# A change to a kernel

A Trainium2 kernel in raw Bass. Each change is traced through the code before it is run; then its result is given, and at the end why.

## The inputs

From the reference program:

~~~python
kernel_name = 'mk_gnn_resnorm_d2_gnn_r8_f70c3b'
~~~

The reference program's inputs, by name, type and shape:

~~~text
x: float32 [1250, 512]
src: int32 [21250]
dst: int32 [21250]
node_vec1: float32 [1250, 1]
L0_gnn_W1: float32 [512, 1024]
L0_gnn_b1: float32 [1024]
L0_gnn_W2: float32 [1024, 512]
L0_gnn_b2: float32 [512]
L0_gnn_eps: float32 [1]
L1_gnn_f_w1: float32 [64, 16]
L1_gnn_f_b1: float32 [16]
L1_gnn_f_w2: float32 [16, 16]
L1_gnn_f_b2: float32 [16]
L1_gnn_s1_w: float32 [4, 16, 512]
L1_gnn_s1_b: float32 [4, 512]
L1_gnn_b1_w: float32 [4, 16, 512]
L1_gnn_b1_b: float32 [4, 512]
L1_gnn_wq: float32 [4, 512, 512]
L1_gnn_bq: float32 [4, 512]
L1_gnn_wk: float32 [4, 512, 512]
L1_gnn_bk: float32 [4, 512]
L1_gnn_wv: float32 [4, 512, 512]
L1_gnn_bv: float32 [4, 512]
L1_gnn_wo: float32 [4, 512, 512]
L1_gnn_bo: float32 [4, 512]
L1_gnn_s2_w: float32 [4, 16, 512]
L1_gnn_s2_b: float32 [4, 512]
L1_gnn_b2_w: float32 [4, 16, 512]
L1_gnn_b2_b: float32 [4, 512]
L1_gnn_m_w1: float32 [4, 512, 512]
L1_gnn_m_b1: float32 [4, 512]
L1_gnn_m_w2: float32 [4, 512, 512]
L1_gnn_m_b2: float32 [4, 512]
~~~

## The kernel

This version passes the check below. Parts that the changes do not touch are left out, as marked.

~~~python
from contextlib import ExitStack
import numpy as np
import concourse.bass as bass
from concourse import mybir
ALU = mybir.AluOpType
ACT = mybir.ActivationFunctionType
AX = mybir.AxisListType
F32 = mybir.dt.float32
F32R = mybir.dt.float32r
BF16 = mybir.dt.bfloat16
F16 = mybir.dt.float16
I32 = mybir.dt.int32
P = 128
N = 1250
D = 512
E = 21250
H1 = 1024
L = 4
H = 4
KD = D // P
NT = -(-N // P)
# ... lines 22 to 28 stand in the diff
EPS = 1e-5
BANK = 512
ROUND = 12582912.0
TWO_PI = (6.28125, 0.0019353071693331003, 1.0253131677018246e-11)
GROUPS = [(0, 512), (512, 512), (1024, N - 1024)]
TILES_OF = [range(0, 4), range(4, 8), range(8, NT)]
NG = NT // 2
UNITS = [(g, h, s) for g in range(NG) for h in range(H) for s in range(2)]
# ... lines 37 to 49 stand in the diff
    for i in range(NT + 1 + late):
        if i < NT:
            jobs.append((product, i, 0))
        if norm0 and 1 <= i <= NT:
            jobs.append(("N0", i - 1, 0))
        if i >= 1 + late:
            jobs += [("FS", i - 1 - late, 0), ("FB", i - 1 - late, 0)]
        if i == 4:
            jobs.append(("W", weights, 0))
        if i >= 3 + late:
            jobs.append(("T", i - 3 - late, 0))
    jobs += [(dense, m, 0) for m in range(KD)]
# ... lines 62 to 70 stand in the diff
    for t in range(2, NT):
        jobs.insert(jobs.index(("WO", t - 2, 0)), ("OS", t, 0))
    return after(jobs, ("M1", 1, 1), ("W", "M2", 0))
def qkv_jobs(product, norm0=False):
    jobs = turned_and_dense(product, "Q", "Q", norm0)
    jobs = after(jobs, ("Q", 1, 1), ("W", "K", 0))
    jobs += [("K", m, g) for g in range(3) for m in range(KD)]
    jobs = after(jobs, ("K", KD - 1, 1), ("W", "V", 0))
    jobs += [("V", t, 0) for t in range(NT)]
    for gh in range(2):
        jobs = after(jobs, ("V", 2 + gh, 0), ("QP", gh, 0))
# ... lines 82 to 84 left out
class Counts:
    def __init__(self, jobs, before=None):
        self.jobs, self.products, self.before = jobs, [], before
        first = before.next_bank if before else 0
        self.made, self.act_out, self.dve_out, self.bank = {}, {}, {}, {}
        made, act, dve = before.end if before else (0, 0, 0)
        for kind, a, b in jobs:
# ... lines 92 to 102 left out
        self.end = (made, act, dve)
# ... lines 104 to 112 left out
        self.made, self.act, self.dve, self.block = made, act, dve, block
def gnn_kernel(nc, x_in, src, dst, noise, W1, b1, W2, b2, eps0, f_w1, f_b1, f_w2, f_b2, s1_w, s1_b,
               b1_w, b1_b, wq, bq, wk, bk, wv, bv, wo, bo, s2_w, s2_b, b2_w, b2_b, m_w1, m_b1,
               m_w2, m_b2, out):
    l0 = Counts(l0_jobs())
    qkv0 = Counts(qkv_jobs("Y", norm0=True), l0)
    wo_m1 = Counts(wo_m1_jobs())
    m2_qkv = Counts(qkv_jobs("M2"), wo_m1)
    m2_last = Counts(m2_last_jobs(), wo_m1)
# ... lines 122 to 134 left out
    last = now(L - 1)
# ... lines 136 to 145 left out
    with ExitStack() as ctx:
        def sb(name, shape, dt=F32):
            return ctx.enter_context(nc.sbuf_tensor(name, shape, dt))
        def sem(name):
            return ctx.enter_context(nc.semaphore(name))
        ident = sb("ident", [P, P])
        ones = sb("ones", [P, P])
        rep = sb("rep", [P, P])
        stat6 = sb("stat6", [P, NT, 6])
        mv = sb("mv", [P, NT, 2])
        rstd = sb("rstd", [P, NT])
# ... lines 157 to 159 left out
        edge = sb("edge", [ET, 2, NEP])
        eps1 = sb("eps1", [P, 1])
        table = sb("table", [1, 3, NT], I32)
        col_bias = sb("col_bias", [P, 3, KD])
        l0_bias = sb("l0_bias", [P, H1 // P])
        f_bias = sb("f_bias", [16, 2])
        SLAB = [("x", 20480), ("cond", 5120), ("q", 20480), ("kh", 40960), ("v", 20480), ("yp", 40960), ("q_parts", 4096),
                ("w", 32768), ("y", 6144), ("film", 4096), ("film_raw", 4096), ("row_bias", 6144)]
        base = -(-nc.sbuf_base // 32) * 32
# ... lines 169 to 173 left out
        def at(part, plus, name, shape, dt=F32):
            return nc.alloc_sbuf_tensor_at(name, shape, dt, offset=offset[part] + plus)
        x = at("x", 0, "x", [P, NT, D])
        cond = at("cond", 0, "cond", [96, N], F32R)
        q = at("q", 0, "q", [P, KD, N])
        kh = at("kh", 0, "kh", [P, 2, KD, NP], F32R)
# ... lines 180 to 185 left out
        w = at("w", 0, "w", [P, 2, 2, KD, D], F32R)
        w_raw = at("w", 0, "w_raw", [P, 2, 2, KD, D])
        s = at("w", 16384, "s", [P, 2, NP])
        y = at("y", 0, "y", [P, 3, D])
        film = at("film", 0, "film", [96, 2 * D], F32R)
        film_raw = at("film_raw", 0, "film_raw_t", [96, 2 * D])
# ... lines 192 to 217 stand in the diff
        idx_in, x_in_s, small_in, noise_in = sem("idx_in"), sem("x_loaded"), sem("small_in"), sem("noise_in")
        w1_in, w2_in, b2_in = sem("w1_in"), sem("w2_in"), sem("b2_in")
# ... lines 220 to 228 stand in the diff
            sem("stats_made"), sem("mean_var_ready"), sem("rstd_ready"), sem("ve"), sem("bias_added"))
        l0_twice, l0_ready = sem("x_twice"), sem("l0_normed")
        mask_ln, mask_dve, mask_ready, mask_saved = sem("mask_ln"), sem("mask_dve"), sem("mask_ready"), [sem(f"mask_saved_{n}") for n in range(2)]
        mask_in = [sem(f"mask_in_{n}") for n in range(5)]
        padded, tails_clear = sem("padding_cleared"), sem("tails_clear")
        w_in = [sem("w_in_first"), sem("w_in_second")]
        w_high, w_ready = sem("w_high"), sem("w_ready")
        bqk_in, mb1_in, film_in = sem("bq_bk_in"), sem("m_b1_in"), sem("film_in")
        bv_in, bo_in, mb2_in = sem("bv_in"), sem("bo_in"), sem("m_b2_in")
        film_hi, film_ready = sem("film_high"), sem("film_ready")
        q_high, q_ready = sem("q_high"), sem("q_ready")
        o_high, o_ready = sem("o_high"), sem("o_ready")
        h_high, h_ready = sem("h_high"), sem("h_ready")
        scored, masked, negm_s, exp_done = sem("scored"), sem("masked"), sem("neg_max"), sem("exp_done")
        den_s, rep_ready = sem("denominator"), sem("reciprocal_spread")
        turned, pT_out, summed, head_out = sem("turned"), sem("weights_out"), sem("summed"), sem("head_out")
        x1_saved, x1_in, added, y_out, out_s = sem("x1_saved"), sem("x1_in"), sem("x1_added"), sem("y_out"), sem("out_written")
        passed = sem("passed_waits")
        block = ctx.enter_context(nc.Block())
        @block.sync
        def _(sp):
            for a, ind in enumerate((src, dst)):
# ... lines 251 to 257 stand in the diff
            sp.dma_start(f_bias[:, 1:2], f_b2.rearrange("(p o) -> p o", o=1)).then_inc(small_in, 16)
            sp.dma_start(eps1[:], eps0.rearrange("(o n) -> o n", o=1).broadcast_to([P, 1])).then_inc(small_in, 16)
            sp.dma_start(l0_bias[:], b1.rearrange("(m p) -> p m", p=P), allow_slow_non_contiguous=True).then_inc(small_in, 16)
            sp.dma_start(x[:, 0:NT - 1, :], x_in[0:(NT - 1) * P].rearrange("(t p) d -> p t d", p=P)).then_inc(x_in_s, 16)
            sp.dma_start(x[0:rows(NT - 1), NT - 1, :], x_in[(NT - 1) * P:N]).then_inc(x_in_s, 16)
# ... lines 263 to 278 left out
            load_col(0, bq, 0, bqk_in)
            load_col(1, bk, 0, bqk_in)
            load_col(2, m_b1, 0, mb1_in)
            load_row(0, bv, 0, bv_in)
            load_row(1, bo, 0, bo_in)
# ... lines 284 to 289 stand in the diff
            load_w("Q", wq, 0)
            sp.wait_ge(l0_twice, 2 * NT)
            load_row(2, m_b2, 0, mb2_in)
            for t in range(NT):
                sp.wait_ge(l0_ready, t + 1)
                sp.dma_start(x_first[t * P:t * P + rows(t)], x[0:rows(t), t, :]).then_inc(x1_saved, 16)
            load_w("K", wk, 0)
            def load_mask(t):
                sp.dma_start(masks[MASK_PLACE[t]][:], mask_dram[t]).then_inc(mask_in[MASK_PLACE[t]], 16)
            def attention_loads(jl, c, i):
                sp.wait_ge(made, c.made + jl.made["Q", KD - 1, 2])
                load_w("V", wv, i)
                load_mask(0)
# ... lines 303 to 310 stand in the diff
                sp.wait_ge(film_ready, 2 * i + 1)
                load_film(i, s2_w, s2_b, b2_w, b2_b)
                sp.wait_ge(made, c.made)
                for t in range(2, NT):
                    if t >= 5:
                        old = max(n for n in range(t) if MASK_PLACE[n] == MASK_PLACE[t])
                        sp.wait_ge(masked, i * U + UNITS.index((old // 2, H - 1, old % 2)) + 1)
# ... lines 318 to 330 left out
                if more:
# ... lines 332 to 334 left out
                    sp.wait_ge(h_ready, (i + 1) * 3 * KD)
                    load_row(2, m_b2, i + 1, mb2_in)
                    load_col(2, m_b1, i + 1, mb1_in)
                    sp.wait_ge(made, c.made + m2_qkv.made["M2", NT - 1, 0])
                    load_w("K", wk, i + 1)
                    attention_loads(m2_qkv, c, i + 1)
# ... lines 341 to 347 stand in the diff
            for t in range(NT):
                sp.wait_ge(y_out, t + 1)
                sp.dma_start(out[t * P:t * P + rows(t)], x[0:rows(t), t, :]).then_inc(out_s, 16)
            sp.wait_ge(out_s, 16 * NT)
        @block.gpsimd
# ... lines 353 to 361 stand in the diff
            nc.gpsimd.iota(iota_n[:], [[1, NP]], base=0, channel_multiplier=0,
                           allow_small_or_imprecise_dtypes=True).then_inc(consts, 1)
            nc.gpsimd.iota(tl_i32[:], [[1, NE]], base=0, channel_multiplier=0).then_inc(consts, 1)
            nc.gpsimd.iota(rep[0:32, 0:1].bitcast(I32), [[0, 1]], base=1, channel_multiplier=1).then_inc(consts, 1)
            def rstd_of(t, n):
                R = rows(t)
                pool.wait_ge(mv_ready, n + 1)
                pool.sem_inc(passed)
# ... lines 370 to 380 stand in the diff
                nc.gpsimd.tensor_copy(film[:], film_raw[:]).then_inc(film_hi, 1)
                pool.wait_ge(film_hi, n + 1)
                nc.gpsimd.tensor_tensor(film[64:96, :], film_raw[64:96, :], film[64:96, :].bitcast(F32),
                                        ALU.subtract).then_inc(film_ready, 1)
                pool.wait_ge(film_ready, n + 1)
            pool.wait_ge(made, l0.made["NB", KD - 1, 2])
            pool.wait_ge(x_in_s, 32)
            pool.wait_ge(b2_in, 16)
            for t in range(NT):
                xt = x[0:rows(t), t, :]
# ... lines 391 to 396 stand in the diff
                    rstd_of(t, y_stats(t))
                if t >= 1:
                    rstd_of(t - 1, n0_stats(t - 1))
            def add_bias(t, jl, c, row):
                R = rows(t)
                pool.wait_ge(dve_out, c.dve + jl.dve_out["FS", t, 0])
                nc.gpsimd.tensor_tensor(x[0:R, t, :], x[0:R, t, :], row_bias[0:R, row, :], ALU.add).then_inc(biased, 1)
# ... lines 404 to 435 left out
            with pool.Fori(0, L - 1) as i:
                pool_block(now(i, pool), True)
            pool_block(last, False)
            for t in range(NT):
# ... lines 440 to 456 stand in the diff
                nc.scalar.copy(xT[:, :, t * P:t * P + R],
                               ps[:, l0.bank["XT", t, 0], :].rearrange("p (k r) -> p k r", r=P)[:, :, 0:R]).then_inc(act_out, 1)
            for t in range(NT):
# ... lines 460 to 465 stand in the diff
                    act.wait_ge(mask_ready, NT)
                act.wait_ge(made, l0.made[kind, a, b])
                c0, cn = GROUPS[b]
                nc.scalar.activation(hidden[:, a, c0:c0 + cn], ps[:, l0.bank[kind, a, b], 0:cn], ACT.Relu,
                                     bias=l0_bias[:, a:a + 1]).then_inc(act_out, 1)
# ... lines 471 to 478 left out
            def products(jl, c, norm):
                for kind, a, b in jl.jobs:
# ... lines 481 to 492 left out
                    elif kind in ON_SCALAR:
                        act.wait_ge(made, c.made + jl.made[kind, a, b])
                        bank = ps[:, jl.bank[kind, a, b], :]
# ... lines 496 to 499 left out
                        elif kind == "K":
                            c0, cn = GROUPS[b]
                            if (a, b) == (0, 0):
                                act.wait_ge(bqk_in, c.block * 32 + 64)
                            nc.scalar.activation(kh[:, 0, a, c0:c0 + cn], bank[:, 0:cn], ACT.Identity,
                                                 bias=col_bias[:, 1, a:a + 1]).then_inc(act_out, 1)
                        else:
# ... lines 507 to 512 left out
                            nc.scalar.activation(relu_out[:, n % 2, 0:cn], bank[:, 0:cn], ACT.Relu,
                                                 bias=col_bias[:, 2, a:a + 1]).then_inc(act_out, 1)
# ... lines 515 to 547 left out
            products(wo_m1, last, 2 * L - 1)
        @block.vector
        def _(dve):
            step = [0]
            def chain(ins):
                step[0] += 1
# ... lines 554 to 573 stand in the diff
                nc.vector.tensor_copy(idx_f[0:NE - P, 2 * a + 1, :], idx_rows[0:NE - P, 2 * a + 1, :]).then_inc(tiles_s, 1)
            dve.wait_ge(tiles_s, 4)
            for a, R in ((0, P), (1, NE - P)):
                nc.vector.tensor_reduce(span[0:R, 2 * a:2 * a + 1], idx_f[0:R, 2 + a, :], AX.X, ALU.min).then_inc(tiles_s, 1)
# ... lines 578 to 584 stand in the diff
            dve.wait_ge(tiles_s, 12)
            for j in range(NT):
                nc.vector.tensor_scalar(rel[:, 0, j, :], tl[:, 1, :], float(j * P), None, ALU.is_ge)
                chain(nc.vector.tensor_scalar(rel[:, 1, j, :], tl[:, 0, :], float((j + 1) * P), None, ALU.is_lt))
            chain(nc.vector.tensor_tensor(rel[:, 0], rel[:, 0], rel[:, 1], ALU.mult))
            tiles_b = tl_iota[:].rearrange("p (o t) -> p o t", o=1).broadcast_to([1, NT, NE])
# ... lines 591 to 597 left out
            chain(nc.vector.scalar_tensor_tensor(bounds[:, 0, :], bounds[:, 1, :], -1.0, bounds[:, 0, :], ALU.add, ALU.min))
            chain(nc.vector.tensor_tensor(bounds[:, 1, :], bounds[:, 1, :], bounds[:, 0, :], ALU.subtract))
            chain(nc.vector.tensor_scalar(bounds[:, 1, :], bounds[:, 1, :], 0.25, 0.375, ALU.mult, ALU.add))
            chain(nc.vector.tensor_scalar(bounds[:, 1, :], bounds[:, 1, :], ROUND, ROUND, ALU.add, ALU.subtract))
            chain(nc.vector.memset(bounds[:, 2, 0:1], 0.0))
# ... lines 603 to 646 stand in the diff
                dve.wait_ge(stat_s, n + 1)
                dve.sem_inc(passed)
# ... lines 649 to 655 stand in the diff
                nc.vector.tensor_scalar(mask_out[:, t % 2, :], counts[:, t, :], 0.5, NOTHING, ALU.is_lt,
                                        ALU.mult).then_inc(mask_dve, 1)
                dve.wait_ge(mask_dve, 2 * t + 2)
# ... lines 659 to 677 stand in the diff
                wd = rows(2 * g) + rows(2 * g + 1)
                dve.wait_ge(q_high, i * GH + gh + 1)
                nc.vector.tensor_tensor(q_parts[:, gh % 2, 1, 0:wd], q[:, h, g * 2 * P:g * 2 * P + wd],
                                        q_parts[:, gh % 2, 0, 0:wd].bitcast(F32), ALU.subtract).then_inc(q_ready, 1)
            def products(jl, c, norm):
                before = (norm + 1) * NT
                for kind, a, b in jl.jobs:
# ... lines 685 to 707 left out
                    if kind == "M1":
                        c0, cn = GROUPS[b]
# ... lines 710 to 722 left out
                    bank = ps[:, jl.bank[kind, a, b], :]
                    mine = c.dve + jl.dve_out[kind, a, b]
# ... lines 725 to 729 left out
                    elif kind == "Q":
                        c0, cn = GROUPS[b]
# ... lines 732 to 735 left out
                    elif kind == "K":
                        c0, cn = GROUPS[b]
# ... lines 738 to 745 left out
                    elif kind == "Y":
                        dve.wait_ge(l0_twice, 2 * a + 2)
                        nc.vector.tensor_tensor(x[0:R, a, :], bank[0:R, :], x[0:R, a, :], ALU.add).then_inc(dve_out, 1)
                        dve.wait_ge(dve_out, mine)
                        stats(a, y_stats(a))
                    else:
                        second = kind == "M2"
# ... lines 753 to 760 stand in the diff
                dve.wait_ge(made, c.made + jl.made["FS", a, 0])
                if a >= 3:
                    dve.wait_ge(made, c.made + jl.made["T", a - 3, 0])
                nc.vector.scalar_tensor_tensor(y[0:R, a % 3, :], x[0:R, a, :], mv[0:R, a, 0:1],
                                               ps[0:R, jl.bank["FS", a, 0], :], ALU.subtract, ALU.mult).then_inc(dve_out, 1)
                dve.wait_ge(dve_out, c.dve + jl.dve_out["FS", a, 0])
                dve.wait_ge(made, c.made + jl.made["FB", a, 0])
                nc.vector.scalar_tensor_tensor(y[0:R, a % 3, :], y[0:R, a % 3, :], rstd[0:R, a:a + 1],
                                               ps[0:R, jl.bank["FB", a, 0], :], ALU.mult, ALU.add).then_inc(dve_out, 1)
            def attention(c):
# ... lines 771 to 789 left out
                for u, (g, h, k) in enumerate(UNITS):
# ... lines 791 to 812 left out
                    if u == U // 2:
                        p = w_place("WO")
                        dve.wait_ge(w_high, w_index("WO", i) + 1)
                        nc.vector.tensor_tensor(w[:, p, 1, :, :], w_raw[:, p, 1, :, :], w[:, p, 0, :, :].bitcast(F32),
                                                ALU.subtract).then_inc(w_ready, 1)
            products(qkv0, zero_now, 0)
            with dve.Fori(0, L - 1) as i:
                c = now(i, dve)
                attention(c)
                products(wo_m1, c, 2 * i + 1)
                products(m2_qkv, c, 2 * i + 2)
# ... lines 824 to 844 stand in the diff
                nc.tensor.transpose(ps[0:ET, a, P:NE], idx_f[0:NE - P, 2 * a + 1, :], ident[0:NE - P, 0:NE - P])
            for a in range(2):
# ... lines 847 to 880 stand in the diff
                if old in its.dve_out:
                    pe.wait_ge(dve_out, c.dve + its.dve_out[old])
                elif old is not None:
# ... lines 884 to 889 stand in the diff
                    for k in range(KD):
                        mine = nc.tensor.transpose(bank[:, k * P:k * P + R], x[0:R, a, k * P:(k + 1) * P], ident[0:R, 0:R])
                elif kind == "NB":
                    c0, cn = GROUPS[b]
                    for k in range(NT):
# ... lines 895 to 900 stand in the diff
                        pe.wait_ge(w1_in, 16)
                        pe.wait_ge(dve_out, l0.dve_out["NB", KD - 1, b])
                    for k in range(KD):
                        mine = mm(bank[:, 0:cn], w1_l0[:, k, a * P:(a + 1) * P], q[:, k, c0:c0 + cn],
                                  start=(k == 0), stop=(k == KD - 1))
                mine.then_inc(made, 1)
            PARTS = ((1, 0), (0, 1), (0, 0))
            def three_passes(to, left, right, first=True, final=True):
                for n, (a, b) in enumerate(PARTS):
                    mine = mm(to, left(a), right(b), start=first and n == 0, stop=final and n == 2)
                return mine
            def products(jl, c, norm):
                for kind, a, b in jl.jobs:
                    if kind in STEPS:
                        continue
                    bank = bank_of(jl, (kind, a, b), c)
                    if kind in ("FS", "FB"):
                        R = rows(a)
                        if a == 0 and kind == "FS":
                            pe.wait_ge(film_ready, norm + 1)
                        c0 = 0 if kind == "FS" else D
                        mine = mm(bank[0:R, :], cond[:, a * P:a * P + R], film[:, c0:c0 + D], start=True, stop=True)
                    elif kind == "Y":
                        R = rows(a)
                        if a == 0:
                            pe.wait_ge(w2_in, 16)
                        pe.wait_ge(act_out, l0.act_out["H", H1 // P - 1, min(a // 4, 2)])
                        for k in range(H1 // P):
                            mine = mm(bank[0:R, :], hidden[:, k, a * P:a * P + R], w2_l0[:, k, :], start=(k == 0),
                                      stop=(k == H1 // P - 1))
                    elif kind == "T":
                        R = rows(a)
                        pe.wait_ge(dve_out, c.dve + jl.dve_out["FB", a, 0])
                        for k in range(KD):
                            mine = nc.tensor.transpose(bank[:, k * P:k * P + R], y[0:R, a % 3, k * P:(k + 1) * P],
                                                       ident[0:R, 0:R])
                    elif kind in ("Q", "K", "M1"):
                        c0, cn = GROUPS[b]
# ... lines 939 to 943 left out
                        for k in range(KD):
                            mine = three_passes(bank[:, 0:cn], lambda n: w[:, p, n, k, a * P:(a + 1) * P],
                                                lambda n: yT[:, n, k, c0:c0 + cn], k == 0, k == KD - 1)
                    else:
# ... lines 948 to 956 left out
                        for k in range(KD):
                            mine = three_passes(bank[0:R, :], lambda n: left[:, n, k, a * P:a * P + R],
# ... lines 959 to 1036 left out
~~~

## The check

Each version is built for the chip and then run in the instruction-level simulator with its race detector on. The run must end, and the outputs must be finite and agree with the reference within bounds. A version can fail by a data race, a semaphore race, a deadlock, NaN or inf, wrong values, a read of memory that it has not written, or a refusal by the build. The simulator fills memory that was never written with NaN and refuses most reads of bytes that still belong to an earlier tile.

## Change 1, to the kernel above

~~~diff
--- before.py
+++ after.py
@@ -22,7 +22,7 @@
 NP = NT * P
 ET = 125
 NE = E // ET
-BATCH = 2
+HOT = 4
 NEP = 2 * NE + 4
 NOTHING = -1e30
 LOWEST = -1e29
@@ -37,13 +37,21 @@
 def rows(t):
     return min(P, N - t * P)
 ON_SCALAR = ("XT", "H", "M1", "T", "K")
-ON_VECTOR = ("NB", "Y", "WO", "FS", "FB", "T", "M2", "Q", "K", "V")
-STEPS = ("W", "OS", "QP", "N0")
+ON_VECTOR = ("NB", "C1", "C2", "Y", "WO", "FS", "FB", "T", "M2", "Q", "K", "V")
+STEPS = ("W", "OS", "QP", "N0", "SIN", "EXP")
 MASK_PLACE = (0, 1, 2, 3, 4, 0, 2, 3, 4, 0)
+def after(jobs, job, step):
+    n = jobs.index(job) + 1
+    return jobs[:n] + [step] + jobs[n:]
 def l0_jobs():
     jobs = [("XT", t, 0) for t in range(NT)]
     jobs += [("NB", m, g) for g in range(3) for m in range(KD)]
     jobs += [("H", m, g) for g in range(3) for m in range(H1 // P)]
+    for job, step in ((("H", 6, 1), "C2"), (("H", 1, 1), "C1")):
+        for g in (2, 1, 0):
+            jobs = after(jobs, job, (step, g, 0))
+    jobs = after(jobs, ("H", 7, 0), ("SIN", 0, 0))
+    jobs = after(jobs, ("H", 3, 1), ("EXP", 0, 0))
     return jobs
 def turned_and_dense(product, dense, weights, norm0=False):
     jobs, late = [], int(norm0)
@@ -62,9 +70,6 @@
     jobs += [("T", NT - 2, 0), ("T", NT - 1, 0)]
     jobs += [(dense, m, g) for g in (1, 2) for m in range(KD)]
     return jobs
-def after(jobs, job, step):
-    n = jobs.index(job) + 1
-    return jobs[:n] + [step] + jobs[n:]
 def wo_m1_jobs():
     jobs = turned_and_dense("WO", "M1", "M1")
     jobs = [("OS", t, 0) for t in range(2)] + jobs
@@ -192,26 +197,27 @@
         row_bias = at("row_bias", 0, "row_bias_t", [P, 3, D])
         relu_out = v[:, 0:2, :]
         counts = at("kh", 0, "counts", [P, NT, NP])
-        phase = at("kh", 0, "phase", [64, 2, N])
+        phase = at("yp", 20480, "phase", [64, 2, N])
         xT = at("yp", 0, "xT", [P, KD, N])
         mask_out = at("yp", 20480, "mask_out", [P, 2, NP])
         mask_log = at("yp", 30720, "mask_log", [P, 2, NP])
         hidden = at("kh", 0, "hidden", [P, H1 // P, N])
         w1_l0 = at("w", 16384, "w1_l0", [P, KD, H1])
         w2_l0 = at("w", 0, "w2_l0", [P, H1 // P, D])
-        x1 = at("kh", 0, "x1", [P, NT, D])
+        x1 = at("v", 0, "x1", [P, NT, D])
         iota_n = at("yp", 0, "iota_n", [P, NP], F16)
-        hot = at("yp", 2560, "hot", [P, 2 * BATCH, NP + P], BF16)
-        zero = at("yp", 13824, "zero", [1, BANK], BF16)
+        hot = at("yp", 2560, "hot", [P, HOT, NP], BF16)
+        hot_target = at("yp", 12800, "hot_target", [P, HOT, P], BF16)
+        distance = at("yp", 22656, "distance", [P, HOT, P], BF16)
         idx_rows = at("yp", 14848, "idx_rows", [P, 4, ET], I32)
         idx_f = at("yp", 16896, "idx_f", [P, 4, ET])
         span = at("yp", 18944, "span", [P, 4])
         tl = at("yp", 19008, "tl", [1, 2, NE])
         tl_iota = at("yp", 20480, "tl_iota", [1, NE])
         tl_i32 = at("yp", 21504, "tl_i32", [1, NE], I32)
-        bounds = at("yp", 22528, "bounds", [1, 3, NT])
+        bounds = at("yp", 24576, "bounds", [1, 3, NT])
         rel = at("v", 0, "rel_t", [1, 3, NT, NE])
-        emb = at("q", 0, "emb", [64, KD, N])
+        emb = at("v", 0, "emb", [64, KD, N])
         f_mats = at("film_raw", 0, "f_mats", [64, 32])
         ps = ctx.enter_context(nc.psum_tensor("ps", [P, 8, BANK], F32))
         ps_flat = ps[:].rearrange("p b c -> p (b c)")
@@ -220,9 +226,10 @@
         consts = sem("consts")
         idx_t, tiles_s = sem("idx_transposed"), sem("edge_tables")
         dv = sem("dve_step")
-        hot_ready, hot_used = sem("hot_ready"), sem("hot_used")
-        block_counted, counts_out = sem("block_counted"), sem("counts_out")
-        cond_mm, cond_dve, cond_act = sem("cond_mm"), sem("cond_dve"), sem("cond_act")
+        hot_ready, hot_used = sem("hot_sources_ready"), sem("hot_used")
+        distances, targets_ready = sem("distances"), sem("hot_targets_ready")
+        counts_out = sem("counts_out")
+        cond_dve, cond_act = sem("cond_dve"), sem("cond_act")
         made = sem("product_made")
         act_out, dve_out = sem("copied_by_scalar"), sem("copied_by_vector")
         stat_s, mv_ready, rstd_ready, ve_s, biased = (
@@ -251,7 +258,6 @@
                 r = ind.rearrange("(t e) -> t e", e=ET)
                 sp.dma_start(idx_rows[:, 2 * a, :], r[0:P]).then_inc(idx_in, 16)
                 sp.dma_start(idx_rows[0:NE - P, 2 * a + 1, :], r[P:NE]).then_inc(idx_in, 16)
-            sp.dma_start(phase[0:32, 0, :], noise.rearrange("n o -> o n").broadcast_to([32, N])).then_inc(noise_in, 16)
             sp.dma_start(f_mats[0:64, 0:16], f_w1[:, :]).then_inc(small_in, 16)
             sp.dma_start(f_mats[0:16, 16:32], f_w2[:, :]).then_inc(small_in, 16)
             sp.dma_start(f_bias[:, 0:1], f_b1.rearrange("(p o) -> p o", o=1)).then_inc(small_in, 16)
@@ -284,6 +290,9 @@
             for t in range(NT):
                 sp.wait_ge(mask_ready, t + 1)
                 sp.dma_start(mask_dram[t], mask_out[:, t % 2, :]).then_inc(mask_saved[t % 2], 16)
+            for n in range(2):
+                sp.wait_ge(mask_saved[n], 16 * NT // 2)
+            sp.dma_start(phase[0:32, 0, :], noise.rearrange("n o -> o n").broadcast_to([32, N])).then_inc(noise_in, 16)
             sp.wait_ge(padded, 2)
             load_film(0, s1_w, s1_b, b1_w, b1_b)
             sp.wait_ge(made, l0.end[0])
@@ -303,8 +312,6 @@
                 sp.wait_ge(made, c.made + jl.made["K", KD - 1, 2])
                 load_w("WO", wo, i)
                 load_mask(1)
-            for n in range(2):
-                sp.wait_ge(mask_saved[n], 16 * NT // 2)
             attention_loads(qkv0, zero_now, 0)
             def block_loads(c, more):
                 i = c.block
@@ -341,7 +348,7 @@
             with sp.Fori(0, L - 1) as i:
                 block_loads(now(i, sp), True)
             block_loads(last, False)
-            sp.wait_ge(made, last.made + m2_last.end[0])
+            sp.wait_ge(h_ready, L * 3 * KD)
             sp.wait_ge(x1_saved, 16 * NT)
             sp.dma_start(x1[:, 0:NT - 1, :], x_first[0:(NT - 1) * P].rearrange("(t p) d -> p t d", p=P)).then_inc(x1_in, 16)
             sp.dma_start(x1[0:rows(NT - 1), NT - 1, :], x_first[(NT - 1) * P:N]).then_inc(x1_in, 16)
@@ -353,9 +360,9 @@
         def _(pool):
             nc.gpsimd.memset(ident[:], 0.0).then_inc(consts, 1)
             nc.gpsimd.memset(ones[:], 1.0).then_inc(consts, 1)
-            nc.gpsimd.memset(zero[:], 0.0).then_inc(consts, 1)
             nc.gpsimd.memset(half[:], -0.5).then_inc(consts, 1)
-            nc.gpsimd.memset(edge[:], -1.0).then_inc(consts, 1)
+            nc.gpsimd.memset(edge[:, 0, :], -1.0).then_inc(consts, 1)
+            nc.gpsimd.memset(edge[:, 1, :], 1.0).then_inc(consts, 1)
             pool.wait_ge(consts, 5)
             nc.gpsimd.affine_select(out=ident[:], in_=ident[:], compare_op=ALU.not_equal, fill=1.0, base=0,
                                     pattern=[[-1, P]], channel_multiplier=1).then_inc(consts, 1)
@@ -370,11 +377,6 @@
                 nc.gpsimd.tensor_scalar(ve[0:R, t:t + 1], mv[0:R, t, 1:2], EPS, None, ALU.add).then_inc(ve_s, 1)
                 pool.wait_ge(ve_s, n + 1)
                 nc.gpsimd.tensor_tensor(rstd[0:R, t:t + 1], ve[0:R, t:t + 1], half[0:R, :], ALU.pow).then_inc(rstd_ready, 1)
-            pool.wait_ge(cond_mm, 6)
-            nc.gpsimd.memset(film_raw[:], 0.0).then_inc(padded, 1)
-            pool.wait_ge(padded, 1)
-            nc.gpsimd.affine_select(out=film_raw[0:32, 0:D], in_=film_raw[0:32, 0:D], compare_op=ALU.not_equal, fill=1.0,
-                                    base=-17, pattern=[[0, D]], channel_multiplier=1).then_inc(padded, 1)
             def split_film(n):
                 pool.wait_ge(film_in, (n + 1) * 12 * 16)
                 pool.sem_inc(passed)
@@ -391,6 +393,11 @@
                 nc.gpsimd.tensor_tensor(xt, xt, xt, ALU.add).then_inc(l0_twice, 1)
                 pool.wait_ge(l0_twice, 2 * t + 1)
                 nc.gpsimd.tensor_tensor(xt, xt, row_bias[0:rows(t), 2, :], ALU.add).then_inc(l0_twice, 1)
+            pool.wait_ge(made, l0.made["C2", 2, 0])
+            nc.gpsimd.memset(film_raw[:], 0.0).then_inc(padded, 1)
+            pool.wait_ge(padded, 1)
+            nc.gpsimd.affine_select(out=film_raw[0:32, 0:D], in_=film_raw[0:32, 0:D], compare_op=ALU.not_equal, fill=1.0,
+                                    base=-17, pattern=[[0, D]], channel_multiplier=1).then_inc(padded, 1)
             split_film(0)
             for t in range(NT + 1):
                 if t < NT:
@@ -440,17 +447,37 @@
                 rstd_of(t, (2 * L + 1) * NT + t)
         @block.scalar
         def _(act):
-            act.wait_ge(cond_dve, 2)
-            nc.scalar.activation(phase[0:32, 0, :], emb[0:32, 0, :], ACT.Sin).then_inc(cond_act, 1)
-            nc.scalar.activation(phase[32:64, 0, :], emb[0:32, 1, :], ACT.Sin).then_inc(cond_act, 1)
-            act.wait_ge(cond_dve, 3)
-            nc.scalar.activation(emb[0:16, 1, :], emb[0:16, 0, :], ACT.Exp, scale=-1.0).then_inc(cond_act, 1)
-            cps = ps_flat[:, 0:NP].rearrange("p (i d) -> p i d", d=P)
-            act.sem_inc(counts_out)
-            act.wait_ge(cond_mm, 3)
-            with act.Fori(0, NT) as j:
-                act.wait_ge(block_counted, j + 1)
-                nc.scalar.copy(counts[:, :, bass.ds(j * P, P)], cps).then_inc(counts_out, 1)
+            act.wait_ge(tiles_s, 13)
+            cps = [ps_flat[:, BANK * 3 * n:BANK * 3 * n + NP].rearrange("p (i d) -> p i d", d=P) for n in range(2)]
+            def hot_targets(j):
+                first = act.value_load(table[0:1, 0, bass.ds(j, 1)], min_val=0, max_val=NE - 1)
+                quads = act.value_load(table[0:1, 1, bass.ds(j, 1)], min_val=1, max_val=NE // 4 + 1)
+                before = act.value_load(table[0:1, 2, bass.ds(j, 1)], min_val=0, max_val=NT * (NE // 4 + 1))
+                block_start = act.snap(j * P)
+                with act.Fori(0, quads) as k:
+                    t = act.snap(first + k * HOT)
+                    n = act.snap((before + k) * HOT)
+                    for m in range(HOT):
+                        if m % 2 == 0:
+                            act.wait_ge(hot_used, n + m + 2)
+                        nc.scalar.activation(distance[0:ET, m, :], iota_n[0:ET, bass.ds(block_start, P)], ACT.Square,
+                                             bias=edge[:, 1, bass.ds(t + m, 1)]).then_inc(distances, 1)
+                        if m % 2 == 1:
+                            act.wait_ge(distances, n + m + 1)
+                            nc.scalar.activation(hot_target[0:ET, m - 1:m + 1, :], distance[0:ET, m - 1:m + 1, :], ACT.Relu,
+                                                 scale=-1.0, bias=ones[0:ET, 0:1]).then_inc(targets_ready, 1)
+                return before, quads
+            def counts_leave(j, place, quads_done):
+                act.wait_ge(hot_used, quads_done * HOT + HOT)
+                nc.scalar.copy(counts[:, :, bass.ds(j * P, P)], cps[place]).then_inc(counts_out, 1)
+            hot_targets(0)
+            with act.Fori(0, NT // 2 - 1) as jj:
+                for place in range(2):
+                    before, _ = hot_targets(jj * 2 + 1 + place)
+                    counts_leave(jj * 2 + place, place, before)
+            before, quads = hot_targets(NT - 1)
+            counts_leave(NT - 2, 0, before)
+            counts_leave(NT - 1, 1, before + quads)
             for t in range(NT):
                 R = rows(t)
                 act.wait_ge(made, l0.made["XT", t, 0])
@@ -460,6 +487,13 @@
                 act.wait_ge(mask_dve, 2 * t + 1)
                 nc.scalar.activation(mask_log[:, t % 2, :], mask_log[:, t % 2, :], ACT.Ln).then_inc(mask_ln, 1)
             for kind, a, b in l0.jobs:
+                if kind == "SIN":
+                    act.wait_ge(cond_dve, 2)
+                    nc.scalar.activation(phase[0:32, 0, :], emb[0:32, 0, :], ACT.Sin).then_inc(cond_act, 1)
+                    nc.scalar.activation(phase[32:64, 0, :], emb[0:32, 1, :], ACT.Sin).then_inc(cond_act, 1)
+                if kind == "EXP":
+                    act.wait_ge(cond_dve, 3)
+                    nc.scalar.activation(emb[0:16, 1, :], emb[0:16, 0, :], ACT.Exp, scale=-1.0).then_inc(cond_act, 1)
                 if kind != "H":
                     continue
                 if (a, b) == (0, 0):
@@ -554,20 +588,6 @@
                 ins.then_inc(dv, 1)
                 dve.wait_ge(dv, step[0])
             dve.wait_ge(consts, 9)
-            freq = rep[0:32, 1:2]
-            chain(nc.vector.tensor_copy(freq, rep[0:32, 0:1].bitcast(I32)))
-            chain(nc.vector.tensor_scalar(freq, freq, float(np.float32(2.0 * np.pi / 16)), None, ALU.mult))
-            dve.wait_ge(noise_in, 16)
-            ph, kk = phase[0:32, 0, :], phase[0:32, 1, :]
-            chain(nc.vector.tensor_scalar(ph, ph, freq, None, ALU.mult))
-            chain(nc.vector.tensor_scalar(kk, ph, float(1.0 / (2.0 * np.pi)), ROUND, ALU.mult, ALU.add))
-            chain(nc.vector.tensor_scalar(kk, kk, ROUND, None, ALU.subtract))
-            for part in TWO_PI:
-                chain(nc.vector.scalar_tensor_tensor(ph, kk, -part, ph, ALU.mult, ALU.add))
-            nc.vector.tensor_scalar(emb[0:32, 0, :], ph, 3.1415925, -3.1415925, ALU.min, ALU.max).then_inc(cond_dve, 1)
-            dve.wait_ge(cond_dve, 1)
-            chain(nc.vector.scalar_tensor_tensor(kk, emb[0:32, 0, :], -1.0, emb[0:32, 0, :], ALU.mult, ALU.max))
-            nc.vector.tensor_scalar(emb[0:32, 1, :], kk, -1.0, float(np.pi / 2), ALU.mult, ALU.add).then_inc(cond_dve, 1)
             dve.wait_ge(idx_in, 64)
             for a in range(2):
                 nc.vector.tensor_copy(idx_f[:, 2 * a, :], idx_rows[:, 2 * a, :]).then_inc(tiles_s, 1)
@@ -578,7 +598,7 @@
                 nc.vector.tensor_reduce(span[0:R, 2 * a + 1:2 * a + 2], idx_f[0:R, 2 + a, :], AX.X, ALU.max).then_inc(tiles_s, 1)
             dve.wait_ge(idx_t, 1)
             nc.vector.tensor_copy(edge[:, 0, 0:NE], ps[0:ET, 0, 0:NE]).then_inc(tiles_s, 1)
-            nc.vector.tensor_copy(edge[:, 1, 0:NE], ps[0:ET, 1, 0:NE]).then_inc(tiles_s, 1)
+            nc.vector.tensor_scalar(edge[:, 1, 0:NE], ps[0:ET, 1, 0:NE], -1.0, None, ALU.mult).then_inc(tiles_s, 1)
             for a in range(2):
                 nc.vector.tensor_copy(tl[:, a, :], ps[0:1, 2 + a, 0:NE]).then_inc(tiles_s, 1)
             chain(nc.vector.tensor_copy(tl_iota[:], tl_i32[:]))
@@ -603,44 +623,21 @@
             for j in range(1, NT):
                 chain(nc.vector.tensor_tensor(bounds[:, 2, j:j + 1], bounds[:, 2, j - 1:j], bounds[:, 1, j - 1:j], ALU.add))
             nc.vector.tensor_copy(table[:], bounds[:]).then_inc(tiles_s, 1)
-            dve.wait_ge(cond_mm, 3)
             dve.wait_ge(small_in, 16 * 6)
-            dve.wait_ge(cond_act, 2)
-            nc.vector.tensor_scalar(emb[0:16, 0, :], ps_flat[0:16, 4 * BANK:4 * BANK + N], f_bias[:, 0:1], None,
-                                    ALU.add).then_inc(cond_dve, 1)
-            dve.wait_ge(cond_act, 3)
-            chain(nc.vector.tensor_scalar(emb[0:16, 1, :], emb[0:16, 1, :], 1.0, None, ALU.add))
-            chain(nc.vector.reciprocal(emb[0:16, 1, :], emb[0:16, 1, :]))
-            nc.vector.tensor_tensor(emb[0:16, 2, :], emb[0:16, 0, :], emb[0:16, 1, :], ALU.mult).then_inc(cond_dve, 1)
-            chain(nc.vector.memset(emb[0:32, 3, :], 1.0))
-            dve.wait_ge(cond_mm, 6)
-            chain(nc.vector.tensor_scalar(emb[0:16, 3, :], ps_flat[0:16, 4 * BANK:4 * BANK + N], f_bias[:, 1:2], None, ALU.add))
-            nc.vector.tensor_copy(cond[0:32, :], emb[0:32, 3, :]).then_inc(cond_dve, 1)
-            dve.wait_ge(cond_dve, 5)
-            nc.vector.tensor_copy(cond[64:96, :], emb[0:32, 3, :]).then_inc(cond_dve, 1)
-            nc.vector.tensor_tensor(cond[32:64, :], emb[0:32, 3, :], cond[0:32, :].bitcast(F32),
-                                    ALU.subtract).then_inc(cond_dve, 1)
-            dve.wait_ge(cond_dve, 7)
             chain(nc.vector.tensor_scalar(eps1[:], eps1[:], 1.0, None, ALU.add))
             dve.wait_ge(tiles_s, 13)
-            dve.sem_inc(hot_used, 2)
+            dve.sem_inc(hot_used, HOT)
             with dve.Fori(0, NT) as j:
                 first = dve.value_load(table[0:1, 0, bass.ds(j, 1)], min_val=0, max_val=NE - 1)
                 quads = dve.value_load(table[0:1, 1, bass.ds(j, 1)], min_val=1, max_val=NE // 4 + 1)
                 before = dve.value_load(table[0:1, 2, bass.ds(j, 1)], min_val=0, max_val=NT * (NE // 4 + 1))
-                block_start = dve.snap(j * P)
                 with dve.Fori(0, quads) as k:
-                    t = dve.snap(first + k * 4)
-                    n = dve.snap((before + k) * 2)
-                    for m in range(2 * BATCH):
-                        if m % BATCH == 0:
-                            dve.wait_ge(hot_used, n + m // BATCH + 1)
-                        nc.vector.tensor_scalar(hot[0:ET, m, 0:NP], iota_n[0:ET], edge[:, 0, bass.ds(t + m, 1)], None,
-                                                ALU.is_equal)
-                        ins = nc.vector.tensor_scalar(hot[0:ET, m, NP:NP + P], iota_n[0:ET, bass.ds(block_start, P)],
-                                                      edge[:, 1, bass.ds(t + m, 1)], None, ALU.is_equal)
-                        if m % BATCH == BATCH - 1:
-                            ins.then_inc(hot_ready, 1)
+                    t = dve.snap(first + k * HOT)
+                    n = dve.snap((before + k) * HOT)
+                    for m in range(HOT):
+                        dve.wait_ge(hot_used, n + m + 1)
+                        nc.vector.tensor_scalar(hot[0:ET, m, :], iota_n[0:ET], edge[:, 0, bass.ds(t + m, 1)], None,
+                                                ALU.is_equal).then_inc(hot_ready, 1)
             def stats(t, n):
                 R = rows(t)
                 nc.vector.bn_stats(stat6[0:R, t, :], x[0:R, t, :]).then_inc(stat_s, 1)
@@ -649,7 +646,7 @@
                 nc.vector.bn_aggr(mv[0:R, t, :], stat6[0:R, t, :]).then_inc(mv_ready, 1)
             def mask_tile(t):
                 if t == 0:
-                    dve.wait_ge(counts_out, NT + 1)
+                    dve.wait_ge(counts_out, NT + 2)
                 if t >= 2:
                     dve.wait_ge(mask_saved[t % 2], 16 * (t // 2))
                 nc.vector.tensor_scalar(mask_log[:, t % 2, :], counts[:, t, :], 1.0, None, ALU.max).then_inc(mask_dve, 1)
@@ -659,19 +656,63 @@
                 dve.wait_ge(mask_ln, t + 1)
                 nc.vector.tensor_tensor(mask_out[:, t % 2, :], mask_out[:, t % 2, :], mask_log[:, t % 2, :],
                                         ALU.add).then_inc(mask_ready, 1)
+            def noise_phases():
+                freq = rep[0:32, 1:2]
+                chain(nc.vector.tensor_copy(freq, rep[0:32, 0:1].bitcast(I32)))
+                chain(nc.vector.tensor_scalar(freq, freq, float(np.float32(2.0 * np.pi / 16)), None, ALU.mult))
+                dve.wait_ge(noise_in, 16)
+                dve.wait_ge(made, l0.made["NB", KD - 1, 2])
+                ph, kk = phase[0:32, 0, :], phase[0:32, 1, :]
+                chain(nc.vector.tensor_scalar(ph, ph, freq, None, ALU.mult))
+                chain(nc.vector.tensor_scalar(kk, ph, float(1.0 / (2.0 * np.pi)), ROUND, ALU.mult, ALU.add))
+                chain(nc.vector.tensor_scalar(kk, kk, ROUND, None, ALU.subtract))
+                for part in TWO_PI:
+                    chain(nc.vector.scalar_tensor_tensor(ph, kk, -part, ph, ALU.mult, ALU.add))
+                nc.vector.tensor_scalar(emb[0:32, 0, :], ph, 3.1415925, -3.1415925, ALU.min, ALU.max).then_inc(cond_dve, 1)
+                dve.wait_ge(cond_dve, 1)
+                chain(nc.vector.scalar_tensor_tensor(kk, emb[0:32, 0, :], -1.0, emb[0:32, 0, :], ALU.mult, ALU.max))
+                nc.vector.tensor_scalar(emb[0:32, 1, :], kk, -1.0, float(np.pi / 2), ALU.mult, ALU.add).then_inc(cond_dve, 1)
+            def silu():
+                dve.wait_ge(dve_out, l0.dve_out["C1", 2, 0])
+                dve.sem_inc(cond_dve, 1)
+                dve.wait_ge(cond_act, 3)
+                chain(nc.vector.tensor_scalar(emb[0:16, 1, :], emb[0:16, 1, :], 1.0, None, ALU.add))
+                chain(nc.vector.reciprocal(emb[0:16, 1, :], emb[0:16, 1, :]))
+                nc.vector.tensor_tensor(emb[0:16, 2, :], emb[0:16, 0, :], emb[0:16, 1, :], ALU.mult).then_inc(cond_dve, 1)
+                chain(nc.vector.memset(emb[0:32, 3, :], 1.0))
+            def condition_parts():
+                dve.wait_ge(dve_out, l0.dve_out["C2", 2, 0])
+                nc.vector.tensor_copy(cond[0:32, :], emb[0:32, 3, :]).then_inc(cond_dve, 1)
+                dve.wait_ge(cond_dve, 5)
+                nc.vector.tensor_copy(cond[64:96, :], emb[0:32, 3, :]).then_inc(cond_dve, 1)
+                nc.vector.tensor_tensor(cond[32:64, :], emb[0:32, 3, :], cond[0:32, :].bitcast(F32),
+                                        ALU.subtract).then_inc(cond_dve, 1)
+                dve.wait_ge(cond_dve, 7)
             for kind, a, b in l0.jobs:
                 if kind not in ON_VECTOR:
                     continue
+                if kind == "NB" and b * KD + a < NT:
+                    mask_tile(b * KD + a)
+                c0, cn = GROUPS[b if kind == "NB" else a]
+                if (kind, a, b) == ("C1", 0, 0):
+                    noise_phases()
+                dve.wait_ge(made, l0.made[kind, a, b])
+                bank = ps[:, l0.bank[kind, a, b], :]
                 if kind == "NB":
-                    if b * KD + a < NT:
-                        mask_tile(b * KD + a)
-                    dve.wait_ge(made, l0.made[kind, a, b])
-                    bank = ps[:, l0.bank[kind, a, b], :]
                     if (a, b) == (0, 0):
                         dve.wait_ge(act_out, l0.act_out["XT", NT - 1, 0])
-                    c0, cn = GROUPS[b]
                     nc.vector.scalar_tensor_tensor(q[:, a, c0:c0 + cn], xT[:, a, c0:c0 + cn], eps1[:, 0:1],
                                                    bank[:, 0:cn], ALU.mult, ALU.add).then_inc(dve_out, 1)
+                elif kind == "C1":
+                    nc.vector.tensor_scalar(emb[0:16, 0, c0:c0 + cn], bank[0:16, 0:cn], f_bias[:, 0:1], None,
+                                            ALU.add).then_inc(dve_out, 1)
+                    if a == 2:
+                        silu()
+                else:
+                    nc.vector.tensor_scalar(emb[0:16, 3, c0:c0 + cn], bank[0:16, 0:cn], f_bias[:, 1:2], None,
+                                            ALU.add).then_inc(dve_out, 1)
+                    if a == 2:
+                        condition_parts()
             nc.vector.memset(v[:, NT - 1, :], 0.0).then_inc(tails_clear, 1)
             def q_part(gh, i):
                 g, h = gh // H, gh % H
@@ -753,8 +794,19 @@
                         dve.wait_ge(biased, (2 * c.block + second) * NT + a + 1)
                         nc.vector.tensor_tensor(x[0:R, a, :], bank[0:R, :], x[0:R, a, :], ALU.add).then_inc(dve_out, 1)
                         dve.wait_ge(dve_out, mine)
-                        if jl is not m2_last:
-                            stats(a, (2 * c.block + 2 + second) * NT + a)
+                        if jl is m2_last:
+                            if a == 0:
+                                dve.wait_ge(x1_in, 32)
+                            nc.vector.tensor_tensor(x[0:R, a, :], x[0:R, a, :], x1[0:R, a, :], ALU.add).then_inc(added, 1)
+                            dve.wait_ge(added, a + 1)
+                        stats(a, (2 * c.block + 2 + second) * NT + a)
+                        if jl is m2_last and a >= 1:
+                            last_norm(a - 1)
+            def last_norm(t):
+                R = rows(t)
+                dve.wait_ge(rstd_ready, (2 * L + 1) * NT + t + 1)
+                nc.vector.tensor_scalar(x[0:R, t, :], x[0:R, t, :], mv[0:R, t, 0:1], rstd[0:R, t:t + 1],
+                                        ALU.subtract, ALU.mult).then_inc(y_out, 1)
             def norm_tile(jl, c, n, a):
                 R = rows(a)
                 dve.wait_ge(rstd_ready, n + 1)
@@ -824,21 +876,11 @@
             attention(last)
             products(wo_m1, last, 2 * L - 1)
             products(m2_last, last, 2 * L)
-            dve.wait_ge(x1_in, 32)
-            for t in range(NT):
-                R = rows(t)
-                nc.vector.tensor_tensor(x[0:R, t, :], x[0:R, t, :], x1[0:R, t, :], ALU.add).then_inc(added, 1)
-                dve.wait_ge(added, t + 1)
-                stats(t, (2 * L + 1) * NT + t)
-            for t in range(NT):
-                R = rows(t)
-                dve.wait_ge(rstd_ready, (2 * L + 1) * NT + t + 1)
-                nc.vector.tensor_scalar(x[0:R, t, :], x[0:R, t, :], mv[0:R, t, 0:1], rstd[0:R, t:t + 1],
-                                        ALU.subtract, ALU.mult).then_inc(y_out, 1)
+            last_norm(NT - 1)
         @block.tensor
         def _(pe):
             mm = nc.tensor.matmul
-            pe.wait_ge(consts, 6)
+            pe.wait_ge(consts, 7)
             pe.wait_ge(tiles_s, 8)
             for a in range(2):
                 nc.tensor.transpose(ps[0:ET, a, 0:P], idx_f[:, 2 * a, :], ident[:])
@@ -847,34 +889,29 @@
                 nc.tensor.transpose(ps[0:1, 2 + a, 0:P], span[:, a:a + 1], ident[:])
                 mine = nc.tensor.transpose(ps[0:1, 2 + a, P:NE], span[0:NE - P, 2 + a:3 + a], ident[0:NE - P, 0:NE - P])
             mine.then_inc(idx_t, 1)
-            pe.wait_ge(cond_act, 2)
-            pe.wait_ge(small_in, 16 * 6)
-            for g, (c0, cn) in enumerate(GROUPS):
-                mm(ps[0:16, 4 + g, 0:cn], f_mats[0:64, 0:16], phase[0:64, 0, c0:c0 + cn], start=True, stop=True).then_inc(cond_mm, 1)
-            pe.wait_ge(cond_dve, 4)
-            for g, (c0, cn) in enumerate(GROUPS):
-                mm(ps[0:16, 4 + g, 0:cn], f_mats[0:16, 16:32], emb[0:16, 2, c0:c0 + cn], start=True, stop=True).then_inc(cond_mm, 1)
             pe.wait_ge(tiles_s, 13)
-            with pe.Fori(0, NT) as j:
+            def count_block(j, place):
                 quads = pe.value_load(table[0:1, 1, bass.ds(j, 1)], min_val=1, max_val=NE // 4 + 1)
                 before = pe.value_load(table[0:1, 2, bass.ds(j, 1)], min_val=0, max_val=NT * (NE // 4 + 1))
                 pe.wait_ge(counts_out, j + 1)
-                for b in range(3):
-                    mm(ps[:, b, :], zero[:, 0:P], zero[:, 0:BANK], start=True, stop=False, skip_group_check=True)
-                with pe.Fori(0, quads) as k:
-                    n = pe.snap((before + k) * 2)
-                    for m in range(2 * BATCH):
-                        if m % BATCH == 0:
-                            pe.wait_ge(hot_ready, n + m // BATCH + 1)
+                def quad(n, pairs, first):
+                    for m in range(HOT):
+                        pe.wait_ge(hot_ready, n + m + 1)
+                        if m % 2 == 0:
+                            pe.wait_ge(targets_ready, pairs + m // 2 + 1)
                         for i in range(NT):
-                            mine = mm(ps_flat[:, i * P:(i + 1) * P], hot[0:ET, m, i * P:(i + 1) * P],
-                                      hot[0:ET, m, NP:NP + P], start=False, stop=False, skip_group_check=True)
-                        if m % BATCH == BATCH - 1:
-                            mine.then_inc(hot_used, 1)
-                for b in range(3):
-                    mine = mm(ps[:, b, :], zero[:, 0:P], zero[:, 0:BANK], start=False, stop=True, skip_group_check=True)
-                mine.then_inc(block_counted, 1)
-            pe.wait_ge(counts_out, NT + 1)
+                            c0 = place * 3 * BANK + i * P
+                            mine = mm(ps_flat[:, c0:c0 + P], hot[0:ET, m, i * P:(i + 1) * P], hot_target[0:ET, m, :],
+                                      start=first and m == 0, stop=True, skip_group_check=True)
+                        mine.then_inc(hot_used, 1)
+                quad(pe.snap(before * HOT), pe.snap(before * 2), True)
+                with pe.Fori(1, quads) as k:
+                    quad(pe.snap((before + k) * HOT), pe.snap((before + k) * 2), False)
+            pe.sem_inc(counts_out, 2)
+            with pe.Fori(0, NT // 2) as jj:
+                count_block(jj * 2, 0)
+                count_block(jj * 2 + 1, 1)
+            pe.wait_ge(counts_out, NT + 2)
             pe.wait_ge(x_in_s, 32)
             def bank_of(jl, key, c):
                 old, its = jl.eight_before(jl.products.index(key))
@@ -884,6 +921,8 @@
                     pe.wait_ge(act_out, c.act + its.act_out[old])
                 return ps[:, jl.bank[key], :]
             for kind, a, b in l0.jobs:
+                if kind in STEPS:
+                    continue
                 bank = bank_of(l0, (kind, a, b), zero_now)
                 if kind == "XT":
                     R = rows(a)
@@ -895,6 +934,15 @@
                         R = rows(k)
                         mine = mm(bank[:, 0:cn], x[0:R, k, a * P:(a + 1) * P], counts[0:R, k, c0:c0 + cn],
                                   start=(k == 0), stop=(k == NT - 1))
+                elif kind == "C1":
+                    pe.wait_ge(cond_act, 2)
+                    pe.wait_ge(small_in, 16 * 6)
+                    c0, cn = GROUPS[a]
+                    mine = mm(bank[0:16, 0:cn], f_mats[0:64, 0:16], phase[0:64, 0, c0:c0 + cn], start=True, stop=True)
+                elif kind == "C2":
+                    pe.wait_ge(cond_dve, 4)
+                    c0, cn = GROUPS[a]
+                    mine = mm(bank[0:16, 0:cn], f_mats[0:16, 16:32], emb[0:16, 2, c0:c0 + cn], start=True, stop=True)
                 elif kind == "H":
                     c0, cn = GROUPS[b]
                     if a == 0:
~~~

### Trace

1. The hunks, in order.
   - Constants: `BATCH` becomes `HOT = 4`. Jobs: `C1`, `C2` join `ON_VECTOR`, `SIN`, `EXP` join `STEPS`; `after` moves up; `l0_jobs` inserts them.
   - Layout: `phase` to yp+20480, `x1` and `emb` to v, `hot` split into `hot` and `hot_target`, `distance` new, `zero` gone, `bounds` moved.
   - Semaphores: `distances`, `targets_ready` new; `block_counted`, `cond_mm` gone.
   - SP: noise load after the mask saves; the `mask_saved` waits move; `x1` load waits on `h_ready`.
   - Pool: `edge` memset in two halves; `film_raw` clearing moved behind `C2`.
   - ScalarE: builds `hot_target`, copies `counts` out in two PSUM places; `SIN`/`EXP` moved.
   - VectorE: builds only `hot`; condition work moved into the job loop; `x1` add and `last_norm` interleaved with `m2_last`.
   - TensorE: `consts` 7; `count_block` with two places; zero matmuls gone; `C1`, `C2` become jobs.

2. Job order. After `H(7,0)` comes `SIN`; then H(0,1), H(1,1), C1 0,1,2, H(2,1), H(3,1), `EXP`, up to H(6,1), C2 0,1,2. The insertion loop runs g = 2,1,0 at one place, so the final order is 0,1,2. `if kind in STEPS: continue` keeps steps out of the PE loop.

3. Byte layout of yp. `iota_n` 0–2560; `hot` 4·1280·2 = 10240, to 12800; `hot_target` 4·128·2 = 1024, to 13824; `idx_rows` from 14848; `tl_i32` 21504+680 = 22184; `distance` 22656–23680; `bounds` from 24576. These are disjoint. `phase` is 20480+10000 = 30480, over `mask_out` (20480–30720). SP waits each `mask_saved` for 80 before loading noise, so the last mask writes and their DMA reads are past.

4. Does `emb` at v collide with `counts`? `counts` is 51200 bytes from kh, 10240 of them in v. The first `emb` write follows `dve.wait_ge(made, l0.made["NB", KD - 1, 2])`, and NB is the last reader of `counts` on another engine; VectorE's own reads, in `mask_tile`, are behind its `mask_dve` waits. `rel` in v dies before `tiles_s` 13, for which ScalarE waits before writing `counts`. The later `memset(v[:, NT - 1, :])` touches 18432–20480, where only `emb[:,3]` lives; its readers are behind `dve.wait_ge(cond_dve, 7)`.

5. Constants. Pool makes 5 memsets, 1 select and 3 iotas: 9, matching VectorE's wait; PE's 7 is reachable. The target padding 1.0 stands for −(−1), so the distance (n+1)² is at least 1 and the Relu of 1−d gives 0. Real targets give 0 → 1, 1 → 0; larger squares rounded to bf16 stay above 1. `iota_n` to 1279 is exact in fp16. Operands are SBUF, legal for ScalarE.

6. Handshakes over hot slots. VectorE seeds `hot_used` with 4. For global tile T it waits T+1, meaning tile T−4 was consumed: T=0 waits 1, T=4 waits 5. ScalarE at even m waits n+m+2, covering both slots of the pair; T=4 waits 6, thus tiles 0 and 1. PE waits `hot_ready` T+1 and `targets_ready` pairs+m//2+1: T=0 needs 1, T=2 needs 2, T=4 (pairs = 2) needs 3. `Relu` waits `distances` n+m+1 before reading. Each count lines up.

7. Two PSUM places. PE adds 2 to `counts_out`; block 0 waits 1, block 1 waits 2, block 2 waits 3, which needs block 0's copy. ScalarE prepares block j+1's targets before copying j, waiting `quads_done * HOT + HOT`. The last block 9 waits 10, needing eight copies, blocks 0–7; these come inside ScalarE's loop, whose last trip (jj=3) prepares blocks 7 and 8 and copies 6 and 7. Targets for 9 follow, then copies 8 and 9; total 12 = NT+2. Places are banks 0–2 and 3–5, so copy and matmul use different banks. No cycle here.

8. What replaces the zeroing? Formerly a zero matmul with `start=True` covered each whole bank, and every count matmul had `start=False`. Now:
   `start=first and m == 0` inside `for i in range(NT)`, writing `ps_flat[:, c0:c0 + P]` with c0 = place·1536 + 128i. Four i share one 512-column bank: {0,1,2,3}, {4,5,6,7}, {8,9}.
   The PSUM page in the Trainium skill says a starting matmul clears the written bits of its whole 2 KiB bank over the quadrants written, without clearing the data.

9. By hand, place 0, first quad, m=0. i=0 clears bank 0 and sets bits for columns 0–127. i=1 clears bank 0 again, then sets 128–255. i=2 and i=3 repeat this. At the end only 384–511 have bits; bank 1 only i=7; bank 2 only i=9 (columns 128–255 of that bank).
   m=1, `start=False`: i=0 finds its bits clear and overwrites tile 0's counts. So do i=1, 2, 4, 5, 6, 8. For i=3, 7, 9 the bits are set and it adds. From m=2 on all bits are set and everything accumulates.
   The lost part is the entire m=0 edge tile of the block, for seven of ten source tiles.

10. Could m=0 be empty or covered later? `first` is the block's first edge tile in `table`, used by `hot` at `edge[:, 0, t + m]`. `quad(..., True)` is run once per block and the Fori begins at 1, so no later pass revisits it. `skip_group_check=True` silences the group check. All four m always run, so the overwrite occurs even with quads = 1. Every block loses up to 125 edges in those source tiles.

11. Condition chain. `cond_dve`: noise 2, `silu` sem_inc 3 and product 4, condition parts 5 to 7. ScalarE `SIN` waits 2, `EXP` 3; PE C1 waits `cond_act` 2, C2 waits `cond_dve` 4. H(2,1) and H(3,1) do not need silu: the product eight before H(3,1) is H(6,0), freed by ScalarE. VectorE's wait on `EXP` therefore ends. Pool's `film_raw` memset waits for C2's last product, the last reader of `f_mats`. The `b2` load and its place on SP are in left-out lines.

12. Tail. Stats index for the last block: (2(L−1)+2+1)·NT+a = (2L+1)·NT+a, agreeing with `last_norm` and Pool's final loop. `x1` is 20480 bytes, exactly v; `h_ready` reaching L·12 means `relu_out` in v was read, and attention's use of v lies before M1. `last_norm(a-1)` runs for a=1..9 and the final call takes tile 9: ten `y_out`.

13. Weighing. Handshakes, layout and tail close on the printed lines. The repeated bank-clearing start in step 9 is certain on every schedule. It yields finite, too-small counts; these feed NB sums directly, and the attention mask turns a lost single edge into `NOTHING`. Nothing raises an error or NaN there, so the comparison with the reference should be what fails.

Verdict before the run: it gives wrong values (chance of passing: 6 in 100).

### Result

The version failed with a data race.

~~~text
RaceCondition: Single-core race (core 0)
READ(cond_50) without proper synchronization with prior op WRITE(cond_50) which is DVE instruction #317, but this READ is only synchronized with DVE instructions through #316.
Prior Instruction I-2897 : DVE TensorCopy wait:S[copied_by_vector]>=18 out=[dt.float32r@cond_50_set:[[1250, 32], [1, 1250]]] in=[dt.float32@emb_90_set+3750:[[5000, 32], [1, 1250]]]  update:S[cond_dve]++1
Current Instruction I-6924 :  PE Matmult wait:S[film_ready]>=1 out=[dt.float32@ps_set+3584:[[4096, 128], [1, 512]]] in=[dt.float32r@film_66_set:[[1024, 96], [1, 512]], dt.float32r@cond_50_set:[[1250, 96], [1, 128]]] start_tensor_calc=True stop_tensor_calc=True tile_size=(128, 128) tile_position=(0, 0)  update:S[product_made]++1
~~~

## Trying a fix

The message names `cond_50`: DVE #317 is the `tensor_copy` to `cond[0:32]` in `condition_parts`, waiting for `copied_by_vector` 18. The PE matmul I-6924 is the first `FS`; its `film_ready` wait orders `film`, not `cond`, and PE is ordered with DVE only through #316. Formerly all `cond` writes came before DVE built `hot`, so `hot_ready` ordered them. The change moved them behind `C2`, whose copy-outs precede #317, and gave PE no new wait. A repair must wait for all three `cond` writes, `cond_dve` 5, 6 and 7; the first `FS` reader is the nearest place. Step 9 of the trace also found a fault that this stop hides: each `start` clears its bank's written bits. Only the first tile of each bank, where `c0 % BANK` is 0, may start; the others overwrite onto clear bits.

~~~diff
--- before.py
+++ after.py
@@ -903,5 +903,5 @@
                             c0 = place * 3 * BANK + i * P
                             mine = mm(ps_flat[:, c0:c0 + P], hot[0:ET, m, i * P:(i + 1) * P], hot_target[0:ET, m, :],
-                                      start=first and m == 0, stop=True, skip_group_check=True)
+                                      start=first and m == 0 and c0 % BANK == 0, stop=True, skip_group_check=True)
                         mine.then_inc(hot_used, 1)
                 quad(pe.snap(before * HOT), pe.snap(before * 2), True)
@@ -966,4 +966,5 @@
                         R = rows(a)
                         if a == 0 and kind == "FS":
+                            pe.wait_ge(cond_dve, 7)
                             pe.wait_ge(film_ready, norm + 1)
                         c0 = 0 if kind == "FS" else D
~~~

`cond_dve` reaches 7 without needing any FS product, so the wait ends and covers all three parts of `cond`; in later blocks it is already met. In each place, tiles 0, 4 and 8 open the three banks, the other tiles overwrite at m=0, and later m add everywhere. No count or space changes. The remaining risk is another lost ordering from the moved work, with `v`, `film_raw` or the tail the likeliest places. Chance of passing: 73 in 100.

The patched version passed the check.

The run confirms that both hunks together pass; neither was run alone, so it does not prove the `start` hunk, and the patched version was not run on a chip. By the code the `cond_dve` wait cures the race and gives up no part of the change. It stands at every first FS, though it orders something only at the first one. One wait on the PE before the qkv0 products would also do.

## Why change 1 failed

The rule comes from the code and the message: a reader on another engine must be ordered, by its own wait or through a chain of waits, behind an increment that can only be made once the write is complete.

In the passing kernel VectorE's `dve.wait_ge(cond_dve, 7)` stood before the hot loop, so every `hot_ready` that the PE awaited carried it.

A chip has the same gap: the Trainium skill's architecture overview calls unsynchronised access a real hazard. The products in between probably hide it by timing (not run).

The trace in hindsight. Step 11 went wrong. It counted "condition parts 5 to 7" and listed the waits of C1, C2, `SIN` and `EXP`, but never asked who reads `cond`. Step 13's statement that the handshakes close was therefore false, and so was its ranking: the detector stops the run before outputs are compared.

Steps 8 to 10 hold by the Trainium skill's PSUM page. That second fault was not what the failing run reported, and no run tested it alone. The patched version does not have it, since `c0 % BANK == 0` starts each bank once in a block, at i = 0, 4 and 8.

To carry over. When a producer block moves later on its engine, list every reader of its outputs on other engines, and find for each a wait, direct or through a chain of waits, on an increment that can only be made once the last write is complete. An earlier handshake may have carried that order only by its position.
